# A change to a kernel

A Trainium2 kernel in raw Bass. Each change is traced through the code before it is run; then its result is given, and at the end why.

## The inputs

The reference program's inputs, by name, type and shape:

~~~text
L0_attn_hidden_states: float32 [16, 256, 128]
L0_attn_Wq: float32 [128, 128]
L0_attn_Wk: float32 [128, 128]
L0_attn_Wv: float32 [128, 128]
L0_attn_Wg: float32 [128, 128]
L0_attn_Wo: float32 [128, 128]
L0_attn_sk_w1: float32 [128, 16]
L0_attn_sk_w2: float32 [16, 256]
L0_attn_sk_b2: float32 [256]
L0_attn_sv_w1: float32 [128, 16]
L0_attn_sv_w2: float32 [16, 256]
L0_attn_sv_b2: float32 [256]
L0_attn_gnorm_w: float32 [32]
L0_ffn_router_ln_w: float32 [128]
L0_ffn_router_ln_b: float32 [128]
L0_ffn_router_w: float32 [128, 8]
L0_ffn_router_b: float32 [8]
L0_ffn_exp_ln_w: float32 [8, 128]
L0_ffn_exp_ln_b: float32 [8, 128]
L0_ffn_w1: float32 [8, 128, 512]
L0_ffn_b1: float32 [8, 512]
L0_ffn_w2: float32 [8, 512, 128]
L0_ffn_b2: float32 [8, 128]
L0_ffn_out_ln_w: float32 [128]
L0_ffn_out_ln_b: float32 [128]
L0_c: float32 [16, 128]
L0_wmod: float32 [128, 768]
~~~

## The kernel

This version passes the check below. Parts that the changes do not touch are left out, as marked.

~~~python
import numpy as np
from contextlib import ExitStack
import concourse.bass as bass
from concourse import mybir
F32 = mybir.dt.float32
BF16 = mybir.dt.bfloat16
U32 = mybir.dt.uint32
ACT = mybir.ActivationFunctionType
ALU = mybir.AluOpType
AX = mybir.AxisListType
P = 128
NB = 16
T = 256
D = 128
H = 4
HD = D // H
M = 64
LOW = 16
NE = 8
FF = 512
NC = FF // P
NT = NB * T // P
EPS = 1e-5
CLAMP = 32.0
UNROLL = 4
LAST_LAG = 4
NC2 = 2 * NT
RW = D + 3
REGION = 2 * NB * T
PADROW = NE * REGION
SPARE = P * NC2
BTW = D + NC + 3
WBW = FF + BTW
STEPS = 12
NS = -(-(NC2 + NE - 1) // STEPS) * STEPS
NROUND = NS // STEPS
GROUPS = [(b, b + 1) for b in range(0, NB - 2, 2)] + [(NB - 2,), (NB - 1,)]
def build(nc, inp, out):
    with ExitStack() as ctx:
        def sb(name, shape, dt=F32):
            return ctx.enter_context(nc.sbuf_tensor(name, shape, dt))
        outer = ctx
        def sem(name):
            return outer.enter_context(nc.semaphore(name))
        banks = [ctx.enter_context(nc.psum_tensor(f"bank{i}", [P, 512], F32)) for i in range(8)]
        b3, b4, b5, b6, b7 = banks[3:]
# ... lines 47 to 65 left out
        mod_dram = nc.dram_tensor("mod_dram", [NB, 4 * D], F32, kind="Internal").ap()
        R_LNW, R_LNB, R_RW, R_RB, R_GN, R_C, R_B1 = 0, 8, 16, 17, 18, 32, 48
        NROW = R_B1 + NE * NC
        GA, SB_, CB, GB = 0, 1, 2, 3
# ... lines 70 to 73 left out
        xe_dram = nc.dram_tensor("xe_dram", [PADROW + NE * P, RW], F32, kind="Internal").ap()
        wb_dram = nc.dram_tensor("wb_dram", [(NE + 1) * P, WBW], F32, kind="Internal").ap()
        top, topi = sb("top", [P, NT, 8]), sb("topi", [P, NT, 8], U32)
        xrow = sb("xrow", [P, NT, RW])
        iota_e = sb("iota_e", [P, NE])
        ones_b, upper = sb("ones_b", [P, P], BF16), sb("upper", [P, P], BF16)
        CMAX = 8
        onehot, seen = sb("onehot", [P, 2, NE, 1 + CMAX], BF16), sb("seen", [P, 2, NE, 1 + CMAX], BF16)
        region_base = sb("region_base", [P, NE, CMAX], BF16)
        I32 = mybir.dt.int32
        exp_i, row_i = sb("exp_i", [1, NS], I32), sb("row_i", [1, NS], I32)
        ctx = ExitStack()
        bt_sb = sb("bt_sb", [P, NE, BTW])
        padrow = sb("padrow", [P, 2 * NE, RW])
        keep = sb("keep", [P, NE, 1 + CMAX], BF16)
        ranks = sb("ranks", [P, NE, CMAX])
        padslot, iota_p = sb("padslot", [P, NE], U32), sb("iota_p", [P, 1])
        slot, slot_f = sb("slot", [P, NC2], U32), sb("slot_f", [P, CMAX])
        count_i, ntile, tend, jump = sb("count_i", [1, NE], I32), sb("ntile", [1, NE]), sb("tend", [1, NE]), sb("jump", [1, NE])
        past, exp_f, row_f, ebase = sb("past", [1, NE, NS]), sb("exp_f", [1, NS]), sb("row_f", [1, NS]), sb("ebase", [1, NE])
        iota_j = sb("iota_j", [1, NS])
        mv1 = sb("mv1", [P, 2, 2]); st1 = sb("st1", [P, 2, 6]); ve1 = sb("ve1", [P, 2]); rs1 = sb("rs1", [P, 2])
        mv2 = sb("mv2", [P, 2, 2]); st2 = sb("st2", [P, 2, 6]); ve2 = sb("ve2", [P, 2]); rs2 = sb("rs2", [P, 2])
        mv3 = sb("mv3", [P, 2, 2]); st3 = sb("st3", [P, 2, 6]); ve3 = sb("ve3", [P, 2]); rs3 = sb("rs3", [P, 2])
        xn = sb("xn", [P, 2, 2, D])
        hT = sb("hT", [P, 2, T])
# ... lines 100 to 122 left out
        Wob = sb("Wob", [P, 2, D])
        xn2 = sb("xn2", [P, 2, D]); h2 = sb("h2", [P, 2, D]); h2a = sb("h2a", [P, 2, D])
        xhatT = sb("xhatT", [P, 2, T])
        names = """ld_x0 ld_x ld_qk ld_w ld_c ld_wmod ld_rows ld_ffn ld_b2 set_pool set_dve set_zero low2_ld vec_tp vec_rdy silu_e silu_rdy mod_mm mod_rdy mod_st q_rdy modb_ld0 modb_ld1 modb_ld2 modb_ld3
            wkT_tp out_mm pT_tp s_mm s_mm01 a_mm01 wkexp_rdy wkclip_rdy s_copied01 a_copied01 xT_tp xhatT_tp qk_mm v_mm rlog_mm lg_mm a_mm glt_mm lgtok_tp oT_mm skv_mm ms_mm
            lnz_rdy r0_rdy wk_tok_rdy s_copied hT_rdy xhatT_rdy v_rdy rlog_rdy a_copied lT_rdy eg_rdy sq_rdy wexp_rdy pexp_rdy
            rb_mm rb_rdy  rsln_rdy rs_rdy sigln_rdy sig_rdy
              ve1_rdy xn_rdy px_rdy  rz_rdy x1_rdy   ve2_rdy   h2_rdy   ve3_rdy
            xhat_rdy ropemul_rdy lg2_rdy  lgsub_rdy t1_rdy on_rdy  rsum_rdy clip_rdy z_rdy
            set_route pad_fill pad_st padslot_rdy bt_rdy wb_st oh_rdy rank_mm slot_rdy xs_st tot_mm table_rdy
            rstd1_rdy gate_rdy wob_rdy rstd2_rdy s_masked rope_rdy rstd3_rdy a_masked egc_rdy pnorm_rdy dve_chain""".split()
        S = {n: sem(n) for n in names}
        def need(eng, name, batch):
            if isinstance(batch, int) and not 0 <= batch < NB:
                return
            eng.wait_ge(S[name], batch + 1)
        def need_apart(eng, name, batch):
            eng.wait_ge(S["vec_tp"], 1)
            need(eng, name, batch)
        def live(batch):
            return not isinstance(batch, int) or 0 <= batch < NB
        def pipeline(eng, iteration):
            for i in range(NB + LAST_LAG):
                iteration(i, i % UNROLL)
        def group_ending(batch):
            for g, group in enumerate(GROUPS):
                if group[-1] == batch:
                    return g
            return None
        SENT = {b: group[-1] + 5 + n for group in GROUPS for n, b in enumerate(group)}
        def columns(g):
            return 4 * len(GROUPS[g])
        def group_tiles(g):
            return slice(2 * GROUPS[g][0], 2 * GROUPS[g][-1] + 2)
        def slot_loads(batch, slot):
            if isinstance(batch, int):
                return 16 * (batch // 4 + 1)
            return (batch - slot + 4) * 4
        block = ctx.enter_context(nc.Block())
        @block.sync
        def _(sp):
            xv = inp["x"].rearrange("b (c p) d -> p (b c) d", p=P)
            sp.dma_start(x_sb[:, 0:4, :], xv[:, 0:4, :]).then_inc(S["ld_x0"], 16)
            sp.wait_ge(S["ld_c"], 16)
            for dst, name in ((Wq, "Wq"), (Wk, "Wk")):
                sp.dma_start(dst[:], inp[name]).then_inc(S["ld_qk"], 16)
            for dst, name in ((Wqr, "Wq"), (Wkr, "Wk")):
                dv = dst[:].rearrange("p (h two c) -> p h two c", h=H, two=2)
                sv = inp[name].rearrange("p (h two c) -> p h two c", h=H, two=2)
                for half in range(2):
                    sp.dma_start(dv[:, :, half, :], sv[:, :, 1 - half, :]).then_inc(S["ld_qk"], 16)
            for dst, name in ((Wv, "Wv"), (Wg, "Wg"), (Wo, "Wo"), (cosT, "cosT"), (sinT, "sinT"), (routw, "router_w")):
                sp.dma_start(dst[:], inp[name]).then_inc(S["ld_w"], 16)
            sp.dma_start(low1[:, 0:LOW], inp["sk_w1"]).then_inc(S["ld_w"], 16)
            sp.dma_start(low1[:, LOW:2 * LOW], inp["sv_w1"]).then_inc(S["ld_w"], 16)
            sp.dma_start(rbias[:], inp["router_b"].partition_broadcast(P)).then_inc(S["ld_w"], 16)
            sp.dma_start(x_sb[:, 4:NT, :], xv[:, 4:NT, :]).then_inc(S["ld_x"], 16)
            sp.dma_start(bt_sb[:, :, B2 - FF:B2 - FF + D], inp["b2"].rearrange("e d -> (e d)").partition_broadcast(P).rearrange("p (e d) -> p e d", e=NE)).then_inc(S["ld_b2"], 16)
            sp.dma_start(w2s[:], inp["w2"].rearrange("e (c p) d -> p e c d", p=P)).then_inc(S["ld_ffn"], 16)
            sp.wait_ge(S["mod_rdy"], 2)
            sp.dma_start(mod_dram, mod_rows[:]).then_inc(S["mod_st"], 16)
            sp.wait_ge(S["mod_st"], 16)
            sp.wait_ge(S["ld_b2"], 16)
            sp.wait_ge(S["bt_rdy"], 1)
            wv = wb_dram.rearrange("(e p) w -> p e w", p=P)
            sp.dma_start(wv[:, 0:NE, FF:WBW], bt_sb[:]).then_inc(S["wb_st"], 16)
            sp.dma_start(wv[:, NE, FF:WBW], bt_sb[:, NE - 1, :]).then_inc(S["wb_st"], 16)
            def iteration(i, k):
                if live(i):
                    need(sp, "h2_rdy", i - 4)
                    if isinstance(i, int):
                        src = mod_dram[i, 0:3 * D]
                    else:
                        src = mod_dram[bass.ds(i, 1), 0:3 * D].squeeze(0)
                    sp.dma_start(modb[:, k, :], src.partition_broadcast(P)).then_inc(S[f"modb_ld{k}"], 16)
                if i == 3:
                    sp.dma_start(wb_dram[0:NE * P, 0:FF], inp["w1"].rearrange("e p i -> (e p) i")).then_inc(S["wb_st"], 16)
                    sp.dma_start(wb_dram[NE * P:(NE + 1) * P, 0:FF], inp["w1"][NE - 1]).then_inc(S["wb_st"], 16)
            pipeline(sp, iteration)
            sp.wait_ge(S["wb_st"], 64)
            sp.wait_ge(S["pad_fill"], 16)
            sp.wait_ge(S["xs_st"], 16 * NC2)
        N_QK, N_W = 6, 9
        @block.gpsimd
        def _(pool):
            def gate_step(a, k):
                need(pool, "sig_rdy", a)
                nc.gpsimd.tensor_tensor(gate[:, k, :], g_sb[:, k % 2, :], eg[:, k % 2, :], ALU.mult).then_inc(S["gate_rdy"], 1)
            nc.gpsimd.memset(ident[:], 1.0).then_inc(S["set_pool"], 1)
            nc.gpsimd.memset(headmean[:], 1.0 / HD).then_inc(S["set_pool"], 1)
            nc.gpsimd.memset(halves[:], -0.5).then_inc(S["set_pool"], 1)
            nc.gpsimd.memset(headmask[:], 1.0).then_inc(S["set_pool"], 1)
            pool.wait_ge(S["set_pool"], 4)
            nc.gpsimd.affine_select(out=ident[:], in_=ident[:], compare_op=ALU.is_equal, fill=0.0, base=0,
                                    pattern=[[-1, P]], channel_multiplier=1).then_inc(S["set_pool"], 1)
            for n, hm in enumerate((headmean[:].rearrange("p (h c) -> p h c", h=H), headmask[:])):
                w = hm.shape[2]
                nc.gpsimd.affine_select(out=hm, in_=hm, compare_op=ALU.is_ge, fill=0.0, base=0,
                                        pattern=[[-HD, H], [0, w]], channel_multiplier=1).then_inc(S["set_pool"], 1)
                pool.wait_ge(S["set_pool"], 6 + 2 * n)
                nc.gpsimd.affine_select(out=hm, in_=hm, compare_op=ALU.is_ge, fill=0.0, base=HD - 1,
                                        pattern=[[HD, H], [0, w]], channel_multiplier=-1).then_inc(S["set_pool"], 1)
            small = dict(allow_small_or_imprecise_dtypes=True)
            nc.gpsimd.memset(padrow[:], 0.0)
            nc.gpsimd.memset(upper[:], -1.0)
            nc.gpsimd.memset(ones_b[:], 1.0)
            nc.gpsimd.memset(keep[:], 1.0).then_inc(S["set_route"], 1)
            pool.wait_ge(S["set_route"], 1)
            nc.gpsimd.iota(padrow[:, :, D], pattern=[[2 * P, 2 * NE]], base=SPARE, channel_multiplier=2, **small)
            nc.gpsimd.memset(padrow[:, :, D + 1], -1.0)
            nc.gpsimd.affine_select(out=upper[:], in_=upper[:], compare_op=ALU.is_ge, fill=0.0, base=0,
                                    pattern=[[-1, P]], channel_multiplier=1)
            nc.gpsimd.memset(keep[:, :, 0], 0.0)
            nc.gpsimd.iota(iota_e[:], pattern=[[1, NE]], base=0, channel_multiplier=0, **small)
            nc.gpsimd.iota(bt_sb[:, :, EXPERT - FF], pattern=[[1, NE]], base=0, channel_multiplier=0, **small)
            nc.gpsimd.iota(iota_p[:], pattern=[[0, 1]], base=0, channel_multiplier=1, **small)
            nc.gpsimd.iota(iota_j[:], pattern=[[1, NS]], base=0, channel_multiplier=0, **small)
            nc.gpsimd.iota(ebase[:], pattern=[[REGION, NE]], base=1 - P, channel_multiplier=0, **small)
            nc.gpsimd.memset(onehot[:, 0, :, 0], 0.0)
            nc.gpsimd.iota(region_base[:], pattern=[[REGION // P, NE], [0, CMAX]], base=0, channel_multiplier=0, **small)
            nc.gpsimd.iota(xrow[:, :, D], pattern=[[2, NT]], base=0, channel_multiplier=NC2, **small).then_inc(S["set_route"], 1)
            def scatter(batch, column):
                g = group_ending(batch) if group_ending(batch) is not None else group_ending(batch + 1)
                pool.wait_ge(S["slot_rdy"], g + 1)
                tile = 2 * batch + column // 2
                nc.gpsimd.indirect_dma_start(xe_dram, bass.IndirectOffsetOnAxis(slot[:, 4 * batch + column:4 * batch + column + 1], 0),
                                             xrow[:, tile, :], None).then_inc(S["xs_st"], 16)
            def scatter_some(i, quarter):
                for batch in (i - 5, i - 6):
                    if live(batch) and SENT[batch] == i:
                        scatter(batch, quarter)
            def iteration(i, k):
# ... lines 255 to 261 left out
                if live(c):
                    pool.wait_ge(S[f"modb_ld{kc}"], slot_loads(c, kc))
                    if isinstance(c, int) and c == 0:
                        pool.wait_ge(S["vec_rdy"], 2)
                    need(pool, "out_mm", c - 2)
                    nc.gpsimd.tensor_tensor(Wob[:, kc % 2, :], Wog[:], modb[:, kc, GA * D:(GA + 1) * D],
# ... lines 268 to 297 left out
                if live(b):
                    need(pool, "rsum_rdy", b)
                    for tile in range(2):
                        v = lgs[:, kb % 2, tile, :].rearrange("p (h m) -> p h m", h=H)
# ... lines 302 to 304 left out
            def causal01(buf):
                d = buf[:, 0:2, :].rearrange("p two (h t) -> p (two h) t", h=2)[:, :, 0:P]
                nc.gpsimd.affine_select(out=d, in_=d, compare_op=ALU.is_ge, fill=0.0, base=0, pattern=[[0, H], [1, P]], channel_multiplier=-1)
            def causal2(buf, name):
                d = buf[:, 2, :].rearrange("p (h t) -> p h t", h=H)
                nc.gpsimd.affine_select(out=d, in_=d, compare_op=ALU.is_ge, fill=0.0, base=0, pattern=[[0, H], [1, P]],
                                        channel_multiplier=-1).then_inc(S[name], 1)
            pipeline(pool, iteration)
            for column in range(4):
                scatter(NB - 1, column)
            pool.wait_ge(S["padslot_rdy"], 1)
            for e in range(NE):
                nc.gpsimd.indirect_dma_start(xe_dram, bass.IndirectOffsetOnAxis(padslot[:, e:e + 1], 0), padrow[:, e, :], None).then_inc(S["pad_st"], 16)
        @block.scalar
        def _(act):
            act.wait_ge(S["set_zero"], 1)
            rows = ((R_C, NB, "c"), (R_LNW, NE, "exp_ln_w"), (R_LNB, NE, "exp_ln_b"), (R_B1, NE * NC, "b1"), (R_RW, 1, "router_ln_w"), (R_RB, 1, "router_ln_b"))
            for r, n, name in rows:
                src = inp[name] if n > 1 else inp[name].unsqueeze(0)
                if name == "b1":
                    src = src.rearrange("e (c p) -> (e c) p", p=P)
                act.dma_start(vec_rows[r:r + n, :], src).then_inc(S["ld_c" if name == "c" else "ld_rows"], 16)
            act.dma_start(vec_rows[R_GN:R_GN + 1, :].rearrange("o (h c) -> o h c", h=H),
                          inp["gnorm_w"].unsqueeze(0).unsqueeze(1).broadcast_to([1, H, HD])).then_inc(S["ld_rows"], 16)
# ... lines 329 to 337 left out
            def iteration(i, k):
# ... lines 339 to 344 left out
                if live(e):
                    need(act, "ms_mm", e)
                    need(act, "t1_rdy", e - 1)
                    nc.scalar.activation(rs[:], b6[:, 0:T], ACT.Ln, bias=eps_col).then_inc(S["rsln_rdy"], 1)
                    need(act, "rsln_rdy", e)
                    nc.scalar.activation(rs[:], rs[:], ACT.Exp, scale=-0.5).then_inc(S["rs_rdy"], 1)
# ... lines 351 to 357 left out
                if live(a):
# ... lines 359 to 362 left out
                    nc.scalar.activation(hT[:, k % 2, :], b3[:, 0:T], ACT.Identity, bias=saT[:, bass.ds(a, 1)],
                                         scale=caT[:, bass.ds(a, 1)]).then_inc(S["hT_rdy"], 1)
                if live(d):
                    need(act, "xhatT_tp", d)
# ... lines 367 to 378 left out
                if live(d):
                    need(act, "rlog_mm", d)
                    nc.scalar.copy(rlog[:, bass.ds(d * 2, 2), :], b3[:, T:T + 2 * NE].rearrange("p (c n) -> p c n", c=2)).then_inc(S["rlog_rdy"], 1)
                if live(a):
                    need(act, "glt_mm", a)
# ... lines 384 to 409 left out
                if live(a):
                    need(act, "egc_rdy", a)
                    nc.scalar.activation(eg[:, k % 2, :], eg[:, k % 2, :], ACT.Ln, bias=1.0).then_inc(S["sigln_rdy"], 1)
                    need(act, "sigln_rdy", a)
                    nc.scalar.activation(eg[:, k % 2, :], eg[:, k % 2, :], ACT.Exp, scale=-1.0).then_inc(S["sig_rdy"], 1)
                if i == 0:
                    act.wait_ge(S["set_route"], 2)
                    act.dma_start(xe_dram[PADROW:PADROW + NE * P, :].rearrange("(n p) w -> p n w", p=P), padrow[:, NE:2 * NE, :]).then_inc(S["pad_fill"], 16)
            pipeline(act, iteration)
        @block.vector
        def _(dve):
            chain = [0]
            def link(ins):
                chain[0] += 1
                ins.then_inc(S["dve_chain"], 1)
                dve.wait_ge(S["dve_chain"], chain[0])
            def mark(ins):
                chain[0] += 1
                ins.then_inc(S["dve_chain"], 1)
                return chain[0]
# ... lines 430 to 439 left out
            link(nc.vector.tensor_copy(vecT[:, 0:NROW], b3[:, 0:NROW]))
            nc.vector.tensor_copy(cT[:, 0, :], vecT[:, R_C:R_C + NB]).then_inc(S["vec_rdy"], 1)
            dve.wait_ge(S["silu_e"], 1)
            link(nc.vector.tensor_scalar(cT[:, 1, :], cT[:, 1, :], 1.0, None, ALU.add))
# ... lines 444 to 446 left out
            nc.vector.tensor_copy(saT[:], b3[:, 0:NB])
            nc.vector.tensor_scalar(caT[:], b3[:, NB:2 * NB], 1.0, None, ALU.add).then_inc(S["mod_rdy"], 1)
            def modulation_rows():
                for n, m in ((0, GA), (1, GB)):
# ... lines 451 to 461 left out
            def ln_sums(src2, st):
                for tile in range(2):
                    last = nc.vector.bn_stats(st[:, tile, :], src2[tile])
                return mark(last)
            def ln_moments(st, mv, ve, n):
                for tile in range(2):
                    last = nc.vector.bn_aggr(mv[:, tile, :], st[:, tile, :])
                link(last)
                nc.vector.tensor_scalar(ve[:], mv[:, :, 1], EPS, None, ALU.add).then_inc(S[f"ve{n}_rdy"], 1)
            def ln_stats(src2, st, mv, ve, n):
                sums = ln_sums(src2, st)
                dve.wait_ge(S["dve_chain"], sums)
                ln_moments(st, mv, ve, n)
            def normalize(dst2, src2, mv, r):
                for tile in range(2):
                    last = nc.vector.tensor_scalar(dst2[tile], src2[tile], mv[:, tile, 0:1], r[:, tile:tile + 1],
                                                   ALU.subtract, ALU.mult)
                return last
            def x_tile(b, tile):
                return x_sb[:, bass.ds(b * 2 + tile, 1), :].squeeze(1) if not isinstance(b, int) else x_sb[:, b * 2 + tile, :]
            def choose(g):
                tiles, n, buf, w = group_tiles(g), columns(g) // 2, g % 2, columns(g)
                dve.wait_ge(S["rlog_rdy"], GROUPS[g][-1] + 1)
                if g == 0:
                    dve.wait_ge(S["rb_rdy"], 1)
                    dve.wait_ge(S["set_route"], 2)
                link(nc.vector.tensor_tensor(rlog[:, tiles, :], rlog[:, tiles, :], rbias[:].unsqueeze(1).broadcast_to([P, n, NE]), ALU.add))
                for j in range(tiles.start, tiles.stop):
# ... lines 490 to 494 left out
                if g >= 2:
                    dve.wait_ge(S["rank_mm"], g - 1)
                if g >= 1:
                    nc.vector.tensor_copy(onehot[:, buf, :, 0], seen[:, 1 - buf, :, columns(g - 1)])
# ... lines 499 to 502 left out
                if w == CMAX:
                    scanned = [t[:].rearrange("p e c -> p (e c)") if t is keep else t[:, buf].rearrange("p e c -> p (e c)") for t in (seen, keep, onehot)]
                    nc.vector.tensor_tensor_scan(scanned[0], scanned[1], scanned[2], 0.0, ALU.mult, ALU.add).then_inc(S["oh_rdy"], 1)
                else:
                    link(nc.vector.tensor_copy(seen[:, buf, :, 0], onehot[:, buf, :, 0]))
                    for c in range(1, 1 + w):
                        last = nc.vector.tensor_tensor(seen[:, buf, :, c], seen[:, buf, :, c - 1], onehot[:, buf, :, c], ALU.add)
                        if c < w:
                            link(last)
                    last.then_inc(S["oh_rdy"], 1)
            def place(g):
                buf, w = g % 2, columns(g)
                dve.wait_ge(S["rank_mm"], g + 1)
                link(nc.vector.tensor_tensor(ranks[:, :, 0:w], b7[:, T:T + NE * w].rearrange("p (e c) -> p e c", e=NE), onehot[:, buf, :, 1:1 + w], ALU.mult))
                c0 = 4 * GROUPS[g][0]
                nc.vector.tensor_reduce(slot_f[:, 0:w], ranks[:, :, 0:w].rearrange("p e c -> p c e"), AX.X, ALU.add).then_inc(S["dve_chain"], 1)
                chain[0] += 1
                dve.wait_ge(S["dve_chain"], chain[0])
                nc.vector.tensor_copy(slot[:, c0:c0 + w], slot_f[:, 0:w]).then_inc(S["slot_rdy"], 1)
            def iteration(i, k):
                a, b, c, e = i, i - 1, i - 2, i - 3
# ... lines 524 to 548 left out
                if live(a):
# ... lines 550 to 552 left out
                    if isinstance(a, int) and a == 0:
                        modulation_rows()
                        dve.wait_ge(S["ld_w"], 16 * N_W)
                        nc.vector.tensor_scalar(Wog[:], Wo[:], vecT[:, R_GN:R_GN + 1], None, ALU.mult)
                        nc.vector.tensor_scalar(routwg[:], routw[:], vecT[:, R_RW:R_RW + 1], None, ALU.mult).then_inc(S["vec_rdy"], 1)
                        dve.wait_ge(S["rb_mm"], 1)
                        nc.vector.tensor_tensor(rbias[:], b6[:, 0:NE], rbias[:], ALU.add).then_inc(S["rb_rdy"], 1)
                        dve.wait_ge(S["set_route"], 2)
                        nc.vector.tensor_copy(bt_sb[:, :, 0:NC], vecT[:, R_B1:R_B1 + NE * NC].rearrange("p (e c) -> p e c", c=NC))
                        nc.vector.tensor_copy(bt_sb[:, :, LNW - FF], vecT[:, R_LNW:R_LNW + NE])
                        nc.vector.tensor_copy(bt_sb[:, :, LNB - FF], vecT[:, R_LNB:R_LNB + NE]).then_inc(S["bt_rdy"], 1)
                if live(b):
                    need(dve, "r0_rdy", b)
# ... lines 566 to 635 left out
                if live(b):
                    dve.wait_ge(S["dve_chain"], sums)
                    nc.vector.reciprocal(rsum[:], mx[:]).then_inc(S["rsum_rdy"], 1)
                if group_ending(i - 4) is not None:
                    choose(group_ending(i - 4))
            pipeline(dve, iteration)
            place(len(GROUPS) - 1)
            tt, ts = nc.vector.tensor_tensor, nc.vector.tensor_scalar
            dve.wait_ge(S["tot_mm"], 1)
            ts(padslot[:], b6[:, 0:NE], iota_p[:], None, ALU.add).then_inc(S["padslot_rdy"], 1)
            link(tt(count_i[:], b6[0:1, 0:NE], ebase[:], ALU.subtract))
            link(ts(count_i[:], count_i[:], 7, None, ALU.logical_shift_right))
            link(ts(ntile[:], count_i[:], 1.0, None, ALU.max))
            link(nc.vector.tensor_tensor_scan(tend[:], ones[0:1, 0:NE], ntile[:], 0.0, ALU.mult, ALU.add))
            link(ts(jump[:], ntile[:], -1.0, float(REGION // P), ALU.mult, ALU.add))
            link(tt(past[:], iota_j[:].unsqueeze(1).broadcast_to([1, NE, NS]), tend[:].unsqueeze(2).broadcast_to([1, NE, NS]), ALU.is_ge))
            link(nc.vector.tensor_reduce(exp_f[:], past[:].rearrange("p e s -> p s e"), AX.X, ALU.add))
            link(tt(past[:], past[:], jump[:].unsqueeze(2).broadcast_to([1, NE, NS]), ALU.mult))
            nc.vector.tensor_scalar(exp_i[:], exp_f[:], float(NE - 1), None, ALU.min)
            link(nc.vector.tensor_reduce(row_f[:], past[:].rearrange("p e s -> p s e"), AX.X, ALU.add))
            link(tt(row_f[:], row_f[:], iota_j[:], ALU.add))
            ts(row_i[:], row_f[:], float(P), None, ALU.mult).then_inc(S["table_rdy"], 1)
        @block.tensor
        def _(pe):
            mm, tp = nc.tensor.matmul, nc.tensor.transpose
            pe.wait_ge(S["set_pool"], 9)
            pe.wait_ge(S["set_route"], 2)
            pe.wait_ge(S["ld_c"], 16)
            pe.wait_ge(S["ld_rows"], 16 * 6)
# ... lines 665 to 668 left out
            mm(b3[:, NB:2 * NB], wmod[:, D:2 * D], cT[:, 3, :], start=True, stop=True)
            mm(b7[0:NB, :], cT[:, 3, :], wmod[:, 2 * D:6 * D], start=True, stop=True).then_inc(S["mod_mm"], 1)
            pe.wait_ge(S["ld_qk"], 16 * N_QK)
            pe.wait_ge(S["set_dve"], 1)
            pe.wait_ge(S["mod_rdy"], 1)
            def rank(g):
                buf, w = g % 2, columns(g)
                o = b7[:, T:T + NE * w].rearrange("p (e c) -> p e c", e=NE)
                pe.wait_ge(S["oh_rdy"], g + 1)
                mm(o, ones_b[:], seen[:, buf, :, 1:1 + w], start=True, stop=False)
                mm(o, ones_b[:], region_base[:, :, 0:w], start=False, stop=False)
                mm(o, upper[:], onehot[:, buf, :, 1:1 + w], start=False, stop=True).then_inc(S["rank_mm"], 1)
            def iteration(i, k):
                a, b, c, e, d = i, i - 1, i - 2, i - 3, i - 4
# ... lines 683 to 697 left out
                if live(e):
                    need(pe, "sq_rdy", e)
                    need(pe, "lgsub_rdy", c)
                    need(pe, "px_rdy", e)
                    mm(b6[:, 0:T], headmean[:], sq[:], start=True, stop=True).then_inc(S["ms_mm"], 1)
                if live(b):
                    need(pe, "rope_rdy", b)
# ... lines 705 to 724 left out
                if live(e):
                    need(pe, "on_rdy", e)
                    need(pe, "wob_rdy", e)
                    if group_ending(i - 5) is not None:
                        pe.wait_ge(S["slot_rdy"], group_ending(i - 5) + 1)
                    for tile in range(2):
                        last = mm(b7[:, tile * D:(tile + 1) * D], onT[:, ke % 2, tile * P:(tile + 1) * P], Wob[:, ke % 2, :],
# ... lines 732 to 755 left out
                if live(a):
                    if isinstance(a, int) and a == 0:
                        pe.wait_ge(S["ld_w"], 16 * N_W)
                        pe.wait_ge(S["low2_ld"], 64)
                        mm(b6[:, 0:NE], vecT[:, R_RB:R_RB + 1].broadcast_to([P, P]), routw[:], start=True, stop=True).then_inc(S["rb_mm"], 1)
                    need(pe, "xhatT_rdy", d)
                    for tile in range(2):
# ... lines 763 to 807 left out
                if live(c):
# ... lines 809 to 811 left out
                    for ch in range(2):
                        for h in range(H):
                            r = A_sb[:, h // 2, (h % 2) * T:(h % 2 + 1) * T] if ch == 0 else A_sb[:, 2, h * P:(h + 1) * P]
                            last = mm(b7[h * HD:(h + 1) * HD, ch * P:T], v_tok[:, kc, ch, h * HD:(h + 1) * HD], r,
                                      start=ch == 0, stop=ch == 1)
# ... lines 817 to 820 left out
            pipeline(pe, iteration)
            pe.wait_ge(S["slot_rdy"], len(GROUPS) - 1)
            rank(len(GROUPS) - 1)
            g = len(GROUPS) - 1
            mm(b6[:, 0:NE], ones_b[:], seen[:, g % 2, :, columns(g)], start=True, stop=False)
            mm(b6[:, 0:NE], ones_b[:], region_base[:, :, 0], start=False, stop=True).then_inc(S["tot_mm"], 1)
        ctx.close()
        ctx = outer
        LAG_T, LAG_U, LAG_D, LAG_S = 3, 4, 5, 7
        RING = dict(gath=4, wb=6, scat=6)
        PAIR = NB // (NROUND - 1)
        GROUP = 4
        NG = NT // GROUP
        olw, olb = sb("olw", [P, D]), sb("olb", [P, D])
        gbb = sb("gbb", [P, NB, D])
        outw = sb("outw", [P, NB, D])
        pw = sb("pw", [P, NT, 4])
        idxr = sb("idxr", [P, RING["scat"]], U32)
        xg = sb("xg", [P, RING["gath"], RW])
        wbg = sb("wbg", [P, RING["wb"], WBW])
# ... lines 841 to 845 left out
        ROWS = SPARE + 4 * NE * P
        y_dram = nc.dram_tensor("y_dram", [ROWS, D], F32, kind="Internal").ap()
# ... lines 848 to 860 left out
        up_bank, down_bank, tile_bank = banks[0:2], banks[2:4], banks[4:6]
        def need_tile(eng, name, n, k):
            if isinstance(n, int) and not 0 <= n * STEPS + k < NS:
                return
            eng.wait_ge(S[name], n * STEPS + k + 1)
        def need_ring(eng, name, n, k):
            if isinstance(n, int) and not 0 <= n * STEPS + k < NS:
                return
            ring = RING[name]
            eng.wait_ge(S[f"{name}{k % ring}"], (n * (STEPS // ring) + k // ring + 1) * 16)
        def has_tile(n, k):
            return not isinstance(n, int) or 0 <= n * STEPS + k < NS
        def tiles(eng, step):
            for k in range(STEPS):
                step(0, k)
            with eng.Fori(1, NROUND) as n:
                for k in range(STEPS):
                    step(n, k)
            for k in range(LAG_S + 1):
                step(NROUND, k)
        def at(table, n, k):
            j = n * STEPS + k
            return table[0:1, j:j + 1] if isinstance(n, int) else table[0:1, bass.ds(j, 1)]
        @block.sync
        def _(sp):
            sp.wait_ge(S["table_rdy"], 1)
            def step(j):
                row = sp.value_load(row_i[0:1, j:j + 1], min_val=0, max_val=PADROW + NE * P - P)
                e = row // REGION
                if j < NE:
                    sp.wait_ge(S["pad_st"], 16 * (j + 1))
                need_tile(sp, "tile_tp", 0, j - RING["gath"])
                need_tile(sp, "idxr_rdy", 0, j - RING["gath"])
                sp.dma_start(xg[:, j % RING["gath"], :], xe_dram[bass.ds(row, P), :]).then_inc(S[f"gath{j % RING['gath']}"], 16)
                need_tile(sp, "y_rdy", 0, j - RING["wb"])
                sp.dma_start(wbg[:, j % RING["wb"], :], wb_dram[bass.ds(e * P, P), :]).then_inc(S[f"wb{j % RING['wb']}"], 16)
                if j == STEPS - 1:
                    sp.dma_start(olw[:], inp["out_ln_w"].partition_broadcast(P)).then_inc(S["f_ld"], 16)
                    sp.dma_start(olb[:], inp["out_ln_b"].partition_broadcast(P)).then_inc(S["f_ld"], 16)
                    sp.dma_start(gbb[:], mod_dram[:, GB * D:(GB + 1) * D].partition_broadcast(P)).then_inc(S["f_ld"], 16)
            for j in range(NS):
                step(j)
            for r in range(RING["scat"]):
                sp.wait_ge(S[f"scat{r}"], 16 * (NS // RING["scat"]))
            yv = y_dram[0:P * NC2, :].rearrange("(p g c) d -> p g (c d)", p=P, g=NG)
            ov = out.rearrange("b (c p) d -> p (b c) d", p=P)
            def load(g, r):
                sp.dma_start(yk[:, r, :, :, :].rearrange("p t k d -> p (t k d)"), yv[:, g, :]).then_inc(S[f"yk_ld{r}"], 16)
            for g in range(NG):
                if g >= 3:
                    sp.wait_ge(S["acc_rdy"], g - 2)
                load(g, g % 3)
            for g in range(NG):
                sp.wait_ge(S["out_rdy"], g + 1)
                sp.dma_start(ov[:, g * GROUP:(g + 1) * GROUP, :], x_sb[:, g * GROUP:(g + 1) * GROUP, :]).then_inc(S["out_st"], 16)
            sp.wait_ge(S["out_st"], 16 * NG)
        @block.gpsimd
        def _(pool):
            nc.gpsimd.memset(halves4[:], -0.5).then_inc(S["f_halves"], 1)
            pool.wait_ge(S["f_halves"], 1)
            def step(n, k):
                kk = (k - LAG_S) % STEPS
                if has_tile(n, k - LAG_S):
                    need_tile(pool, "idxr_rdy", n, k - LAG_S)
                    need_tile(pool, "y_rdy", n, k - LAG_S)
                    nc.gpsimd.indirect_dma_start(y_dram, bass.IndirectOffsetOnAxis(idxr[:, kk % RING["scat"]:kk % RING["scat"] + 1], 0),
                                                 y[:, kk % RING["scat"], :], None).then_inc(S[f"scat{kk % RING['scat']}"], 16)
            for j in range(NS + LAG_S):
                step(j // STEPS, j % STEPS)
            for g in range(NG + 2):
                if g < NG:
                    pool.wait_ge(S["ve4_rdy"], g + 1)
                    if g >= 2:
                        pool.wait_ge(S["yn_rdy"], g - 1)
                    nc.gpsimd.tensor_tensor(rs4[:, g % 2, :], ve4[:], halves4[:], ALU.pow).then_inc(S["rs4_rdy"], 1)
                if g >= 2:
                    pool.wait_ge(S["f_fin"], NROUND)
                    pool.wait_ge(S["yo_rdy"], g - 1)
                    xg_ = x_sb[:, (g - 2) * GROUP:(g - 1) * GROUP, :]
                    nc.gpsimd.tensor_tensor(xg_, xg_, yo[:, g % 2], ALU.add).then_inc(S["out_rdy"], 1)
        @block.scalar
        def _(act):
            act.wait_ge(S["f_s0"], 1)
            nc.scalar.activation(pw[:, :, 1], pw[:, :, 0], ACT.Exp).then_inc(S["f_s"], 1)
            act.wait_ge(S["f_s"], 1)
            nc.scalar.activation(gelu_out[:], pw[:, 0, 1:2], ACT.Gelu)
            def step(n, k):
                if has_tile(n, k - LAG_U):
                    kk = (k - LAG_U) % STEPS
                    r = (k - LAG_U) % 2
                    need_ring(act, "wb", n, k - LAG_U)
                    need_tile(act, "down_mm", n, k - LAG_U - 2)
                    need_tile(act, "up_mm", n, k - LAG_U)
                    for j in range(NC):
                        last = nc.scalar.activation(hid[:, r, j, :], up_bank[r][:, j * P:(j + 1) * P], ACT.Gelu, bias=wbg[:, kk % RING["wb"], B1 + j:B1 + j + 1])
                    last.then_inc(S["hid_rdy"], 1)
            tiles(act, step)
            def first_choice(g):
                act.wait_ge(S[f"yk_ld{g % 3}"], 16 * (g // 3 + 1))
                if g >= 2:
                    act.wait_ge(S["acc_rdy"], g - 1)
                for t in range(GROUP):
                    last = nc.scalar.activation(y0[:, g % 2, t, :], yk[:, g % 3, t, 0, :], ACT.Copy, scale=pw[:, g * GROUP + t, 2:3])
                last.then_inc(S["y0_rdy"], 1)
            first_choice(0)
            first_choice(1)
            for g in range(NG):
                if g + 2 < NG:
                    first_choice(g + 2)
                act.wait_ge(S["nmr_rdy"], g + 1)
                if g >= 1:
                    act.wait_ge(S["yo_rdy"], g)
                for t in range(GROUP):
                    last = nc.scalar.activation(yn[:, t, :], acc[:, g % 2, t, :], ACT.Identity, scale=rs4[:, g % 2, t:t + 1], bias=nmr[:, g % 2, t:t + 1])
                last.then_inc(S["yn_rdy"], 1)
        @block.vector
        def _(dve):
            n_ops = [0]
            def link(ins):
                n_ops[0] += 1
                ins.then_inc(S["f_ops"], 1)
                dve.wait_ge(S["f_ops"], n_ops[0])
# ... lines 983 to 989 left out
            dve.wait_ge(S["ld_ffn"], 16)
            dve.wait_ge(S["table_rdy"], 1)
            def step(n, k):
                if has_tile(n, k - LAG_T):
                    kk = (k - LAG_T) % STEPS
                    g, r, s = kk % RING["gath"], kk % RING["wb"], kk % RING["scat"]
                    need_ring(dve, "scat", n, k - LAG_T - RING["scat"])
                    need_ring(dve, "wb", n, k - LAG_T)
                    need_ring(dve, "gath", n, k - LAG_T)
                    nc.vector.scalar_tensor_tensor(out=idxr[:, s:s + 1], in0=xg[:, g, D + 1:D + 2], scalar=wbg[:, r, EXPERT:EXPERT + 1],
                                                   in1=xg[:, g, D:D + 1], op0=ALU.not_equal, op1=ALU.add).then_inc(S["idxr_rdy"], 1)
                    need_tile(dve, "up_mm", n, k - LAG_T - 2)
                    need_tile(dve, "tile_tp", n, k - LAG_T)
                    ts(xgT[:, kk % 2, :], tile_bank[kk % 2][:, 0:P], wbg[:, r, LNW:LNW + 1], wbg[:, r, LNB:LNB + 1], ALU.mult, ALU.add).then_inc(S["xgT_rdy"], 1)
                    e = dve.value_load(at(exp_i, n, k - LAG_T), min_val=0, max_val=NE - 1)
                    need_tile(dve, "down_mm", n, k - LAG_T - 2)
                    nc.vector.tensor_copy(w2c[:, kk % 2], w2s[:, bass.ds(e, 1), :, :].squeeze(1)).then_inc(S["w2c_rdy"], 1)
                if has_tile(n, k - LAG_D):
                    kk = (k - LAG_D) % STEPS
                    need_ring(dve, "scat", n, k - LAG_D - RING["scat"])
                    need_tile(dve, "down_mm", n, k - LAG_D)
                    tt(y[:, kk % RING["scat"], :], down_bank[kk % 2][:, 0:D], wbg[:, kk % RING["wb"], B2:B2 + D], ALU.add).then_inc(S["y_rdy"], 1)
            def output_factors(n, b0, w):
                gv = gbb[:, bass.ds(b0, w), :]
                tt(outw[:, bass.ds(b0, w), :], gv, olw[:].unsqueeze(1).broadcast_to([P, w, D]), ALU.mult)
                tt(gv, gv, olb[:].unsqueeze(1).broadcast_to([P, w, D]), ALU.mult).then_inc(S["outb_rdy"], 1)
                dve.wait_ge(S["outb_rdy"], n)
                xv = x_sb[:, bass.ds(b0 * 2, 2 * w), :].rearrange("p (b c) d -> p b c d", c=2)
                tt(xv, xv, gv.unsqueeze(2).broadcast_to([P, w, 2, D]), ALU.add).then_inc(S["f_fin"], 1)
            for k in range(STEPS):
                step(0, k)
            dve.wait_ge(S["f_ld"], 48)
            with dve.Fori(1, NROUND) as n:
                for k in range(STEPS):
                    step(n, k)
                    if k == STEPS // 2:
                        output_factors(n, (n - 1) * PAIR, PAIR)
            for k in range(LAG_S + 1):
                step(NROUND, k)
                if k == 0:
                    output_factors(NROUND, (NROUND - 1) * PAIR, NB - (NROUND - 1) * PAIR)
            for g in range(NG + 1):
                if g < NG:
                    dve.wait_ge(S["y0_rdy"], g + 1)
                    if g >= 2:
                        dve.wait_ge(S["yn_rdy"], g - 1)
                    for t in range(GROUP):
                        last = nc.vector.scalar_tensor_tensor(out=acc[:, g % 2, t, :], in0=yk[:, g % 3, t, 1, :], scalar=pw[:, g * GROUP + t, 3:4],
                                                              in1=y0[:, g % 2, t, :], op0=ALU.mult, op1=ALU.add)
                    last.then_inc(S["acc_rdy"], 1)
# ... lines 1040 to 1048 left out
                if g < NG:
# ... lines 1050 to 1053 left out
                    dve.wait_ge(S["mv4_rdy"], g + 1)
                    ts(ve4[:], mv4[:, g % 2, :, 1], EPS, None, ALU.add).then_inc(S["ve4_rdy"], 1)
                if g >= 1:
                    dve.wait_ge(S["yn_rdy"], g)
# ... lines 1058 to 1063 left out
        def _(pe):
            mm = nc.tensor.matmul
            def step(n, k):
                if has_tile(n, k - LAG_T):
                    kk = k - LAG_T
                    need_tile(pe, "xgT_rdy", n, kk - 2)
                    need_ring(pe, "gath", n, kk)
                    nc.tensor.transpose(tile_bank[kk % 2][:, 0:P], xg[:, kk % RING["gath"], 0:D], ident[:]).then_inc(S["tile_tp"], 1)
                if has_tile(n, k - LAG_U):
                    kk = k - LAG_U
                    need_tile(pe, "hid_rdy", n, kk - 2)
                    need_ring(pe, "wb", n, kk)
                    need_tile(pe, "xgT_rdy", n, kk)
                    for j in range(NC):
                        last = mm(up_bank[kk % 2][:, j * P:(j + 1) * P], wbg[:, kk % RING["wb"], j * P:(j + 1) * P], xgT[:, kk % 2, :], start=True, stop=True)
                    last.then_inc(S["up_mm"], 1)
                if has_tile(n, k - LAG_D):
                    kk = k - LAG_D
                    need_tile(pe, "y_rdy", n, kk - 2)
                    need_tile(pe, "hid_rdy", n, kk)
                    need_tile(pe, "w2c_rdy", n, kk)
                    for j in range(NC):
                        last = mm(down_bank[kk % 2][:, 0:D], hid[:, kk % 2, j, :], w2c[:, kk % 2, j, :], start=j == 0, stop=j == NC - 1)
                    last.then_inc(S["down_mm"], 1)
            tiles(pe, step)
_INS = dict(x="L0_attn_hidden_states", Wq="L0_attn_Wq", Wk="L0_attn_Wk", Wv="L0_attn_Wv", Wg="L0_attn_Wg", Wo="L0_attn_Wo",
# ... lines 1090 to 1094 left out
def rope_tables():
    half = HD // 2
    inv_freq = (1.0 / 10000.0 ** (np.arange(half, dtype=np.float32) / half)).astype(np.float32)
    ang = np.arange(T, dtype=np.float32)[None, :] * inv_freq[:, None]
    cos, sin = np.cos(ang), np.sin(ang)
    return (np.ascontiguousarray(np.tile(np.concatenate([cos, cos]), (H, 1))),
            np.ascontiguousarray(np.tile(np.concatenate([-sin, sin]), (H, 1))))
def kernel(**inputs):
    import concourse.bacc as bacc
    from concourse.bass_utils import run_bass_kernel_spmd
    nc = bacc.Bacc("TRN2", target_bir_lowering=False, num_devices=1)
    arrays = {n: np.ascontiguousarray(inputs[full]) for n, full in _INS.items()}
    arrays["cosT"], arrays["sinT"] = rope_tables()
    aps = {n: nc.dram_tensor(f"in_{n}", a.shape, F32, kind="ExternalInput").ap() for n, a in arrays.items()}
    out = nc.dram_tensor("out", [NB, T, D], F32, kind="ExternalOutput").ap()
    build(nc, aps, out)
    r = run_bass_kernel_spmd(nc, [{f"in_{n}": a for n, a in arrays.items()}], core_ids=[0])
    return r.results[0]["out"]
~~~

## The check

Each version is built for the chip and then run in the instruction-level simulator with its race detector on. The run must end, and the outputs must be finite and agree with the reference within bounds. A version can fail by a data race, a semaphore race, a deadlock, NaN or inf, wrong values, a read of memory that it has not written, or a refusal by the build. The simulator fills memory that was never written with NaN and refuses most reads of bytes that still belong to an earlier tile.

## Change 1, to the kernel above

~~~diff
--- before.py
+++ after.py
@@ -87,7 +87,7 @@
         padrow = sb("padrow", [P, 2 * NE, RW])
         keep = sb("keep", [P, NE, 1 + CMAX], BF16)
         ranks = sb("ranks", [P, NE, CMAX])
-        padslot, iota_p = sb("padslot", [P, NE], U32), sb("iota_p", [P, 1])
+        endrow = sb("endrow", [1, NE], I32)
         slot, slot_f = sb("slot", [P, NC2], U32), sb("slot_f", [P, CMAX])
         count_i, ntile, tend, jump = sb("count_i", [1, NE], I32), sb("ntile", [1, NE]), sb("tend", [1, NE]), sb("jump", [1, NE])
         past, exp_f, row_f, ebase = sb("past", [1, NE, NS]), sb("exp_f", [1, NS]), sb("row_f", [1, NS]), sb("ebase", [1, NE])
@@ -129,7 +129,7 @@
             rb_mm rb_rdy  rsln_rdy rs_rdy sigln_rdy sig_rdy
               ve1_rdy xn_rdy px_rdy  rz_rdy x1_rdy   ve2_rdy   h2_rdy   ve3_rdy
             xhat_rdy ropemul_rdy lg2_rdy  lgsub_rdy t1_rdy on_rdy  rsum_rdy clip_rdy z_rdy
-            set_route pad_fill pad_st padslot_rdy bt_rdy wb_st oh_rdy rank_mm slot_rdy xs_st tot_mm table_rdy
+            set_route pad_fill pad_st endrow_rdy bt_rdy wb_st oh_rdy rank_mm slot_rdy xs_st tot_mm table_rdy
             rstd1_rdy gate_rdy wob_rdy rstd2_rdy s_masked rope_rdy rstd3_rdy a_masked egc_rdy pnorm_rdy dve_chain""".split()
         S = {n: sem(n) for n in names}
         def need(eng, name, batch):
@@ -149,7 +149,7 @@
                 if group[-1] == batch:
                     return g
             return None
-        SENT = {b: group[-1] + 5 + n for group in GROUPS for n, b in enumerate(group)}
+        SENT = {b: group[-1] + 5 + (n if group[-1] < NB - 3 else 0) for group in GROUPS for n, b in enumerate(group)}
         def columns(g):
             return 4 * len(GROUPS[g])
         def group_tiles(g):
@@ -158,6 +158,11 @@
             if isinstance(batch, int):
                 return 16 * (batch // 4 + 1)
             return (batch - slot + 4) * 4
+        def put_pad(eng, e):
+            if e < 2:
+                eng.wait_ge(S["endrow_rdy"], 1)
+            row = eng.value_load(endrow[0:1, e:e + 1], min_val=0, max_val=PADROW)
+            eng.dma_start(xe_dram[bass.ds(row, P), :], padrow[:, e, :]).then_inc(S["pad_st"], 16)
         block = ctx.enter_context(nc.Block())
         @block.sync
         def _(sp):
@@ -200,6 +205,8 @@
                     sp.dma_start(wb_dram[NE * P:(NE + 1) * P, 0:FF], inp["w1"][NE - 1]).then_inc(S["wb_st"], 16)
             pipeline(sp, iteration)
             sp.wait_ge(S["wb_st"], 64)
+            for e in range(0, NE, 2):
+                put_pad(sp, e)
             sp.wait_ge(S["pad_fill"], 16)
             sp.wait_ge(S["xs_st"], 16 * NC2)
         N_QK, N_W = 6, 9
@@ -235,7 +242,6 @@
             nc.gpsimd.memset(keep[:, :, 0], 0.0)
             nc.gpsimd.iota(iota_e[:], pattern=[[1, NE]], base=0, channel_multiplier=0, **small)
             nc.gpsimd.iota(bt_sb[:, :, EXPERT - FF], pattern=[[1, NE]], base=0, channel_multiplier=0, **small)
-            nc.gpsimd.iota(iota_p[:], pattern=[[0, 1]], base=0, channel_multiplier=1, **small)
             nc.gpsimd.iota(iota_j[:], pattern=[[1, NS]], base=0, channel_multiplier=0, **small)
             nc.gpsimd.iota(ebase[:], pattern=[[REGION, NE]], base=1 - P, channel_multiplier=0, **small)
             nc.gpsimd.memset(onehot[:, 0, :, 0], 0.0)
@@ -312,9 +318,6 @@
             pipeline(pool, iteration)
             for column in range(4):
                 scatter(NB - 1, column)
-            pool.wait_ge(S["padslot_rdy"], 1)
-            for e in range(NE):
-                nc.gpsimd.indirect_dma_start(xe_dram, bass.IndirectOffsetOnAxis(padslot[:, e:e + 1], 0), padrow[:, e, :], None).then_inc(S["pad_st"], 16)
         @block.scalar
         def _(act):
             act.wait_ge(S["set_zero"], 1)
@@ -416,6 +419,8 @@
                     act.wait_ge(S["set_route"], 2)
                     act.dma_start(xe_dram[PADROW:PADROW + NE * P, :].rearrange("(n p) w -> p n w", p=P), padrow[:, NE:2 * NE, :]).then_inc(S["pad_fill"], 16)
             pipeline(act, iteration)
+            for e in range(1, NE, 2):
+                put_pad(act, e)
         @block.vector
         def _(dve):
             chain = [0]
@@ -642,7 +647,7 @@
             place(len(GROUPS) - 1)
             tt, ts = nc.vector.tensor_tensor, nc.vector.tensor_scalar
             dve.wait_ge(S["tot_mm"], 1)
-            ts(padslot[:], b6[:, 0:NE], iota_p[:], None, ALU.add).then_inc(S["padslot_rdy"], 1)
+            nc.vector.tensor_copy(endrow[:], b6[0:1, 0:NE]).then_inc(S["endrow_rdy"], 1)
             link(tt(count_i[:], b6[0:1, 0:NE], ebase[:], ALU.subtract))
             link(ts(count_i[:], count_i[:], 7, None, ALU.logical_shift_right))
             link(ts(ntile[:], count_i[:], 1.0, None, ALU.max))
@@ -828,7 +833,8 @@
         ctx = outer
         LAG_T, LAG_U, LAG_D, LAG_S = 3, 4, 5, 7
         RING = dict(gath=4, wb=6, scat=6)
-        PAIR = NB // (NROUND - 1)
+        FACTORS = range(4 * STEPS - 8, NS - 8, 4)
+        PAIR = NB // len(FACTORS)
         GROUP = 4
         NG = NT // GROUP
         olw, olb = sb("olw", [P, D]), sb("olb", [P, D])
@@ -871,13 +877,8 @@
         def has_tile(n, k):
             return not isinstance(n, int) or 0 <= n * STEPS + k < NS
         def tiles(eng, step):
-            for k in range(STEPS):
-                step(0, k)
-            with eng.Fori(1, NROUND) as n:
-                for k in range(STEPS):
-                    step(n, k)
-            for k in range(LAG_S + 1):
-                step(NROUND, k)
+            for j in range(NS + LAG_S + 1):
+                step(j // STEPS, j % STEPS)
         def at(table, n, k):
             j = n * STEPS + k
             return table[0:1, j:j + 1] if isinstance(n, int) else table[0:1, bass.ds(j, 1)]
@@ -887,14 +888,14 @@
             def step(j):
                 row = sp.value_load(row_i[0:1, j:j + 1], min_val=0, max_val=PADROW + NE * P - P)
                 e = row // REGION
-                if j < NE:
-                    sp.wait_ge(S["pad_st"], 16 * (j + 1))
+                if j == 0:
+                    sp.wait_ge(S["pad_st"], 16 * NE)
                 need_tile(sp, "tile_tp", 0, j - RING["gath"])
                 need_tile(sp, "idxr_rdy", 0, j - RING["gath"])
                 sp.dma_start(xg[:, j % RING["gath"], :], xe_dram[bass.ds(row, P), :]).then_inc(S[f"gath{j % RING['gath']}"], 16)
                 need_tile(sp, "y_rdy", 0, j - RING["wb"])
                 sp.dma_start(wbg[:, j % RING["wb"], :], wb_dram[bass.ds(e * P, P), :]).then_inc(S[f"wb{j % RING['wb']}"], 16)
-                if j == STEPS - 1:
+                if j == 2 * STEPS:
                     sp.dma_start(olw[:], inp["out_ln_w"].partition_broadcast(P)).then_inc(S["f_ld"], 16)
                     sp.dma_start(olb[:], inp["out_ln_b"].partition_broadcast(P)).then_inc(S["f_ld"], 16)
                     sp.dma_start(gbb[:], mod_dram[:, GB * D:(GB + 1) * D].partition_broadcast(P)).then_inc(S["f_ld"], 16)
@@ -934,7 +935,7 @@
                         pool.wait_ge(S["yn_rdy"], g - 1)
                     nc.gpsimd.tensor_tensor(rs4[:, g % 2, :], ve4[:], halves4[:], ALU.pow).then_inc(S["rs4_rdy"], 1)
                 if g >= 2:
-                    pool.wait_ge(S["f_fin"], NROUND)
+                    pool.wait_ge(S["f_fin"], len(FACTORS))
                     pool.wait_ge(S["yo_rdy"], g - 1)
                     xg_ = x_sb[:, (g - 2) * GROUP:(g - 1) * GROUP, :]
                     nc.gpsimd.tensor_tensor(xg_, xg_, yo[:, g % 2], ALU.add).then_inc(S["out_rdy"], 1)
@@ -1016,18 +1017,13 @@
                 dve.wait_ge(S["outb_rdy"], n)
                 xv = x_sb[:, bass.ds(b0 * 2, 2 * w), :].rearrange("p (b c) d -> p b c d", c=2)
                 tt(xv, xv, gv.unsqueeze(2).broadcast_to([P, w, 2, D]), ALU.add).then_inc(S["f_fin"], 1)
-            for k in range(STEPS):
-                step(0, k)
-            dve.wait_ge(S["f_ld"], 48)
-            with dve.Fori(1, NROUND) as n:
-                for k in range(STEPS):
-                    step(n, k)
-                    if k == STEPS // 2:
-                        output_factors(n, (n - 1) * PAIR, PAIR)
-            for k in range(LAG_S + 1):
-                step(NROUND, k)
-                if k == 0:
-                    output_factors(NROUND, (NROUND - 1) * PAIR, NB - (NROUND - 1) * PAIR)
+            for j in range(NS + LAG_S + 1):
+                step(j // STEPS, j % STEPS)
+                if j in FACTORS:
+                    if j == FACTORS[0]:
+                        dve.wait_ge(S["f_ld"], 48)
+                    n = FACTORS.index(j)
+                    output_factors(n + 1, n * PAIR, PAIR)
             for g in range(NG + 1):
                 if g < NG:
                     dve.wait_ge(S["y0_rdy"], g + 1)
~~~

### Trace

1. The diff in order.
 - `padslot`, `iota_p` are replaced by `endrow` [1, NE] I32. The semaphore `padslot_rdy` becomes `endrow_rdy`.
 - `SENT`: groups whose last batch is 13 or more lose the `n` offset.
 - `put_pad` is added: a wait, a `value_load` and a plain DMA `padrow[:, e, :]` -> `xe_dram`, counting on `pad_st`. SP takes even e, ACT odd e. The Pool pads and the `iota_p` iota go.
 - DVE writes `endrow` from `b6[0:1, 0:NE]`.
 - `FACTORS` is added, and `PAIR = NB // len(FACTORS)`.
 - `tiles` is unrolled. SP waits for all of `pad_st` at j == 0, and the `olw`/`olb`/`gbb` loads move to j == 2 * STEPS.
 - The Pool wait on `f_fin` becomes `len(FACTORS)`. The DVE loop is unrolled and calls `output_factors` at the values of `FACTORS`.

2. `endrow` value and legality. `b6` gets `ones_b` times the last `seen` column plus `ones_b` times `region_base`. The second term is 128 * 64e = 8192e, so row 0 holds 8192e + count_e. That is below 2^24 and exact in fp32. VectorE reads PSUM and writes int32 to SBUF, which is legal. The DVE waits `tot_mm` first, and `endrow_rdy` is on the copy itself. SP meets e = 0 first and ACT e = 1 first, and both have e < 2, so each waits once before its loads. No reader of `padslot` or `iota_p` is printed any more.

3. Do the pad rows collide with the scattered rows, now that they leave Pool's queue? The old code had no completion wait between them either. An expert takes a token at most once, so count_e <= 4096. Pad e covers 8192e + count_e to 8192e + count_e + 127, above the ranks 0..count_e-1 and below 8192(e+1). The `pad_fill` rows start at PADROW = 65536. All are disjoint. The largest start is 57344 + 4096 = 61440, below `max_val`.

4. `pad_st`: 4 DMAs from SP and 4 from ACT, total 128. The only wait is now `16 * NE` = 128, the full count. The Trainium skill's page on DMA says a smaller shared value does not tell which bytes landed, and only the full total is used here. SP still waits `pad_fill` 16 and `xs_st` 1024 in the first block.

5. Is `padrow` overlaid while pads still read it? Counting from the start of the inner stack, `bt_sb` is 8*135*4 = 4320 B and `padrow` 16*131*4 = 8384 B, so it spans 4320..12704. In stack order, phase two places `olw` 0..512, `olb` 512..1024, `gbb` 1024..9216 and `outw` 9216..17408. SP loads `gbb` after its `pad_st` wait of 128. DVE writes `outw` only after `f_ld` 48, which follows those loads. That orders the overlay.

6. Can the moved pads deadlock? `endrow_rdy` needs `tot_mm`, which needs `rank(8)`, which needs `slot_rdy` 8. Then `place(8)` needs `rank_mm` 9. The pads come after `pipeline` on SP and on ACT, so no printed work of that chain stands behind them. No cycle appears.

7. `SENT`. GROUPS are seven pairs, then (14,), (15,). For (10,11), 11 < 13 keeps 16 and 17. For (12,13), both are now 18. Batch 14 gets 19, batch 15 gets 20. At i = 18 the loop tests batches 13 and 12, and both match. At i = 19 only 14 matches. Batch 15 goes in the tail. Every batch is sent once, so `xs_st` still reaches 64 * 16. Batch 13 waits `slot_rdy` 7, the wait batch 12 already had at i = 18. It now leaves at batch + 5, as the singleton 14 does. The lines that fill `xrow` are left out (iteration, choose).

8. Unrolled steps. NT = 32, NC2 = 64, 64 + 8 - 1 = 71, so NS = 72 and NROUND = 6. j runs 0..79, and n = 6 has k = 0..7, the old `LAG_S + 1` trips. At n = 1, k = 0, PE has kk = -3: bank 1, `gath1`, threshold (3 - 1 + 1) * 16 = 48. Tile 9 is the third on ring slot 1, so 48 is right. At n = 6, k = 2, tile 71 uses `gath3` with (18 - 1 + 1) * 16 = 288, and 72/4 = 18 loads agree. `at` with an int n gives static slices.

9. Moved loads. SP issues them at j = 24, after needing `y_rdy` for tile 18. DVE waits `f_ld` 48 at j = 40, after its step, by when it has done y up to tile 35. SP can get to j = 24, so there is no cycle. The waits removed with the loop are this `f_ld` wait, re-added before the first `output_factors`, and no other.

10. Now `FACTORS = range(4 * STEPS - 8, NS - 8, 4)` = range(40, 64, 4) = 40, 44, 48, 52, 56, 60. That is six entries, and 60 is the last below 64. `PAIR` = 16 // 6 = 2. Do the six calls reach all of NB = 16? The calls are:
 - n = 0: batches 0..1
 - n = 3: batches 6..7
 - n = 5: b0 = 10, batches 10..11
 
 Coverage is 12 batches. The old code covered 5 * 3 = 15 and then `NB - (NROUND - 1) * PAIR` = 1 more, 16 in all. The new call passes `PAIR` every time, with no remainder call.

11. Does anything else write `outw[:, 12:16, :]`? The only printed writer is `tt(outw[:, bass.ds(b0, w), :], ...)` inside `output_factors`. The semaphores hide the gap: `outb_rdy` and `f_fin` each reach 6, and Pool waits `f_fin` 6, so the run proceeds. `x_sb` for batches 12..15 also misses its `gv` term, and Pool still adds `yo` into it and SP stores it, groups 6 and 7 (tiles 24..31) included.

12. Who reads `outw`? The lines forming `yo` (1058 to 1063) are left out. `outw` is built as gate times `out_ln_w` for all NB batches, and no other printed use exists, so the read must lie there, from group 6 for batches 12 and 13. Those columns sit at 15360..17408 in the layout of step 5. They lie over the end of `past` (2304 B, [1, NE, NS]), `exp_f`, `row_f`, `iota_j` and the first statistics tiles. The [1, ...] tensors were written on partition 0 only, so their bytes on partitions 1..127 were never written by these names. The rest holds the first phase's data. Either way the read takes bytes that `outw` never received. NaN in the output would be the next symptom.

13. Weighing. Pads, semaphores, `SENT` and unrolled thresholds close. The missing coverage is certain on every schedule: four of sixteen batches have no `outw` and no bias term. It should be met as a read of unwritten or stale bytes when group 6 is finished. NaN is the nearest alternative, and plain wrong values follow if the stale bytes are accepted. The forecast is a failure by an uninitialised read.

Verdict before the run: it reads memory that it has not written, or goes out of bounds (chance of passing: 3 in 100).

### Result

The version read memory that it had not written, or went out of bounds.

~~~text
RuntimeError: Attempt to read data for sbuf tensor outw (id: 114) accessed memory that's potentially conflicting with
  - past (line 41, 
~~~

## Trying a fix

Steps 10 to 12 found this: the message, cut after `past (line 41,`, reports a read of `outw` over bytes of `past`. Six `FACTORS` times `PAIR` = 2 cover 12 of 16 batches. The repair must supply eight pairs; a start of 32 gives them, before the same stop.

~~~diff
--- before.py
+++ after.py
@@ -834,5 +834,5 @@
         LAG_T, LAG_U, LAG_D, LAG_S = 3, 4, 5, 7
         RING = dict(gath=4, wb=6, scat=6)
-        FACTORS = range(4 * STEPS - 8, NS - 8, 4)
+        FACTORS = range(3 * STEPS - 4, NS - 8, 4)
         PAIR = NB // len(FACTORS)
         GROUP = 4
~~~

`FACTORS` becomes 32, 36, ..., 60, eight values, so `PAIR` = 2 reaches batches 0..15 and `f_fin` reaches the 8 that Pool awaits. The `f_ld` wait moves to j = 32, where DVE has already used tile 29; SP issued the three loads at j = 24, so no cycle forms. `outb_rdy` still counts one per call. What remains is a fault in left-out lines or one that the early stop hid, which seems unlikely. Chance of passing: 93 in 100.

The patched version passed the check.

The run confirms that eight calls of two batches satisfy the check; the patched version was not run on a chip. It cures the fault, since every batch now gets its `outw` and its `gv` term. It gives up the first call at j = 40, which moves to 32. A stop of `NS` with the old start would also give eight entries, 40 to 68; no run tested that. Eight calls are not the only repair, as the try's "must supply eight pairs" may suggest: six calls of two and a remainder call of four batches would also cover `NB`, if Pool then waits for 7 on `f_fin`; no run tested that either.

## Why change 1 failed

The rule comes from the code: the number of calls times `PAIR` must equal `NB`, or a remainder call must take what is left. Before the change, five calls of 3 and a last one of `NB - (NROUND - 1) * PAIR` = 1 did that. The change dropped this remainder call. A chip would be harmed too: the code leaves batches 12..15 without their `gv` term and with leftover bytes as factors (not run).

The trace in hindsight. Step 10 decided it by counting calls, and step 11 showed why no semaphore stops the run. Step 12 is loose in its layout: 15360..17408 belongs to batches 12..15 together (batches 12 and 13 alone take 15360..16384), and counted without padding that range also covers `ebase`, all three sets of statistics tiles and the start of `xn`. Step 12 rested on left-out lines for the reader of `outw`; the message confirms that such a read exists but does not print the instruction. Step 7 left the writing of `xrow` open, and step 6 covered only printed work. The patched version keeps the new `SENT`, the split pads and the unrolled steps and passed, which settles those doubts for the simulator only.

To carry over. When a loop's calls are rescheduled and the chunk size is a floor division by the number of calls, multiply the two and compare with the total, above all where the old code had a separate remainder call.
